# Two-layer transformer with self-attention, cross-attention and feed-forward over four batches

A Trainium2 kernel in raw Bass, and a series of changes to it. Each change is traced through the code, then its result is given.

`make_plan` builds one list of steps for 16 attention units, and each engine walks that list in order inside its own block, doing its share of each step. PE writes scores (`st`) into three banks, exponentials fill a ring of six `Pr` buffers, `pv` accumulates in `UB`, and for the first eight units `L` sums the softmax denominators in `LB`. The reciprocals from `rcp` travel through DRAM to `R`, GpSimd multiplies them into the `U` ring, and `wo` projects the result. The other PSUM results (`GENERAL` steps) rotate over three shared banks, and `LB` joins as a fourth after the last `rcp`. Explicit semaphores order the engines, among them `g_ready` and `g_free` per bank, `p_used` for the `Pr` ring, `u_ready` and `u_free` for `UB`, and completion counts for the DMAs.

## The inputs

The reference program's inputs, by name, type and shape:

~~~text
x: float32 [4, 256, 128]
ctx_768: float32 [4, 256, 96]
L0_xattn_Wq1: float32 [128, 1024]
L0_xattn_Wk1: float32 [128, 1024]
L0_xattn_Wv1: float32 [128, 1024]
L0_xattn_Wo1: float32 [1024, 128]
L0_xattn_bo1: float32 [128]
L0_xattn_Wq2: float32 [128, 1024]
L0_xattn_Wk2: float32 [96, 1024]
L0_xattn_Wv2: float32 [96, 1024]
L0_xattn_Wo2: float32 [1024, 128]
L0_xattn_bo2: float32 [128]
L0_xattn_Wp: float32 [128, 1024]
L0_xattn_bp: float32 [1024]
L0_xattn_W2: float32 [512, 128]
L0_xattn_b2: float32 [128]
L0_xattn_g1: float32 [128]
L0_xattn_be1: float32 [128]
L0_xattn_g2: float32 [128]
L0_xattn_be2: float32 [128]
L0_xattn_g3: float32 [128]
L0_xattn_be3: float32 [128]
L1_xattn_ln1_g: float32 [128]
L1_xattn_ln1_b: float32 [128]
L1_xattn_ln2_g: float32 [128]
L1_xattn_ln2_b: float32 [128]
L1_xattn_ln3_g: float32 [128]
L1_xattn_ln3_b: float32 [128]
L1_xattn_q1_w: float32 [128, 128]
L1_xattn_k1_w: float32 [128, 128]
L1_xattn_v1_w: float32 [128, 128]
L1_xattn_o1_w: float32 [128, 128]
L1_xattn_o1_b: float32 [128]
L1_xattn_q2_w: float32 [128, 128]
L1_xattn_k2_w: float32 [128, 96]
L1_xattn_v2_w: float32 [128, 96]
L1_xattn_o2_w: float32 [128, 128]
L1_xattn_o2_b: float32 [128]
L1_xattn_ff1_w: float32 [1024, 128]
L1_xattn_ff1_b: float32 [1024]
L1_xattn_ff2_w: float32 [128, 512]
L1_xattn_ff2_b: float32 [128]
~~~

## The kernel

This version passes the check below. Parts that the changes do not touch are left out, as marked.

~~~python
from contextlib import ExitStack
import numpy as np
import concourse.bass as bass
from concourse import mybir
F32 = mybir.dt.float32
F32R = mybir.dt.float32r
ALU = mybir.AluOpType
ACT = mybir.ActivationFunctionType
AX = mybir.AxisListType
NB, T, D, C, H = 4, 256, 128, 96, 16
DH0, DH1 = 64, 8
NCH = 4
EPS = 1e-5
LEVELS = 255.0
ROUND = 12582912.0
NS, NG, NP, RING = 3, 3, 6, 12
UNITS = 4 * NB
PAIRS = H // 2
L1W = ["q1", "k1", "v1", "o1", "q2", "o2", "k2", "v2"]
FULL = 6
SPLIT = {"q1": 0, "k1": 1, "q2": 2, "k2": 3}
def make_plan():
    plan = []
    def merge(main, side):
        n = max(len(main), 1)
        items = [(8.0 * i / n, 0, i, s) for i, s in enumerate(main)]
        items += [(pos, 1, i, s) for i, (pos, s) in enumerate(side)]
        plan.extend(s for *_, s in sorted(items, key=lambda x: x[:3]))
    def attention_inputs(u, side):
        if u >= UNITS:
            return
        if u < 8:
            for m in range(4):
                side += [(0.45 + 2 * m, ("k", u, m)), (0.95 + 2 * m, ("q", u, m))]
            side += [(2 * (i // 4) + (2.1, 2.7, 3.2, 3.5)[i % 4], ("smax", u, i)) for i in range(12)]
            side.append((5.95, ("mT", u, 0)))
            side += [(4.3, ("v", u, 0)), (6.3, ("v", u, 1))]
        elif u == 8:
            side += [(4.4 + 0.2 * i, ("smax", u, i)) for i in range(8)]
            side.append((6.1, ("mT", u, 0)))
            side.append((2.0, ("v", u, 0)))
        else:
            first, step = {9: (2.4, 0.25), 10: (1.0, 0.38)}.get(u, (0.2, 0.43))
            side += [(first + step * i, ("smax", u, i)) for i in range(16)]
            side.append((max(4.6, first + step * 9), ("mT", u, 0)))
            side.append((7.9, ("mT", u, 1)))
            side.append((1.0, ("v", u, 0)))
    def rest_of_inputs(u, side):
        if u <= 8:
            if u < 8:
                side += [((0.1, 0.7, 1.2, 1.5)[i % 4], ("smax", u, i)) for i in range(12, 16)]
            else:
                side += [(1.0 + 0.15 * (i - 8), ("smax", u, i)) for i in range(8, 16)]
            side.append((1.8 if u < 8 else 2.3, ("mT", u, 1)))
        if u < 8:
            side += [(0.4, ("v", u, 2)), (2.5, ("v", u, 3))]
    plan += [("ln", 0, 0), ("wsplit", 0, 1), ("xh", 0, 0), ("wsplit", 0, 0), ("hT", 0, 0), ("kpad", 0, 0)]
    plan += [("k", 0, 0), ("q", 0, 0), ("k", 0, 1), ("q", 0, 1), ("wsplit", 0, 2), ("ln", 0, 1), ("k", 0, 2), ("q", 0, 2)]
    plan += [("smax", 0, i) for i in range(4)] + [("xh", 0, 1), ("v", 0, 0)]
    plan += [("smax", 0, i) for i in range(4, 8)] + [("mT", 0, 0), ("hT", 0, 1), ("k", 0, 3), ("q", 0, 3), ("v", 0, 1)]
    plan += [("smax", 0, 8), ("smax", 0, 9), ("st", 0, 0), ("smax", 0, 10), ("st", 0, 1), ("smax", 0, 11)]
    for u in range(UNITS + 1):
        main, side = [], []
        if u < UNITS:
            for p in range(PAIRS):
                for jc in range(2):
                    if p + 1 < PAIRS:
                        main.append(("st", u, 2 * p + 2 + jc))
                    elif u + 1 < UNITS:
                        main.append(("st", u + 1, jc))
                if u < 8:
                    main.append(("pv", u, p))
                    if p % 2:
                        main.append(("L", u, p))
                elif p % 2:
                    main.append(("pv", u, p))
        if u < 2:
            side += [(2.7, ("ln", 0, u + 2)), (3.6, ("xh", 0, u + 2)), (4.7, ("hT", 0, u + 2))]
        rest_of_inputs(u, side)
        if u == 0:
            side += [(0.9, ("csplit", 0, 0)), (2.0, ("load", 1, 0))]
        if u == 1:
            side += [(1.2 + 2.0 * k, ("wsplit", 1, k)) for k in range(3)]
        if u == 2:
            side.append((2.0, ("load", 2, 0)))
        if u == 3:
            side += [(2.7, ("wsplit", 2, 0)), (2.8, ("load", 3, 0)), (6.3, ("qstat", 0, 0))]
        if u == 4:
            side.append((0.1, ("qscal", 0, 0)))
        if u in (4, 5):
            side += [((0.4, 2.4, 5.7, 7.0)[k], ("qw", 0, 4 * (u - 4) + k)) for k in range(4)]
        if u == 5:
            side.append((7.8, ("qsplit", 0, 0)))
        if u == 7:
            side.append((2.7, ("load", 4, 0)))
        if u == 9:
            side += [(1.0, ("qstat", 1, 0)), (3.0, ("qscal", 1, 0))]
        if u in (10, 11, 12):
            side += [((0.2, 1.4, 5.7, 7.0)[k], ("qw", 1, 4 * (u - 10) + k)) for k in range(4)]
        if u == 13:
            side.append((2.0, ("qsplit", 1, 0)))
        if 6 <= u <= 13:
            side.append((5.4 if u < 8 else 4.2 if u < 10 else 1.3, ("qk", u + 2, 0)))
        if u == 7:
            side += [(3.2, ("stack", 8, 0)), (6.6, ("stack", 8, 1)), (6.7, ("stack", 9, 2))]
        if 8 <= u <= 13:
            side.append((5.0 if u < 10 else 4.1, ("stack", u + 2, 0)))
        if 9 <= u <= 14:
            side.append((0.05, ("stack", u + 1, 1)))
        attention_inputs(u + 1, side)
        c = u - 1
        if 0 <= c < 8:
            side += [(0.3, ("rcp", c, 0)), (1.2, ("rread", c, 0)), (4.1, ("wo", c, 0))]
            k = 1 + c // 4
            side += [(4.7, ("ln", k, c % 4)), (5.5, ("xh", k, c % 4)), (6.5, ("hT", k, c % 4))]
        elif 8 <= c < UNITS:
            side += [(0.8, ("uT", c, 0)), (1.2, ("uT", c, 1)), (1.8, ("oT", c, 0)), (2.4, ("wo", c, 0))]
            k = 2 + c // 4
            at = 3.5 if u == 9 else 2.7
            side += [(at, ("ln", k, c % 4)), (at + 0.8, ("xh", k, c % 4)), (at + 2.0, ("hT", k, c % 4))]
        for layer, first, start in ((0, 6, 0.4), (1, 13, 5.4)):
            b = u - first
            if 0 <= b < NB:
                f = 4 * layer + b
                side += [(start + 0.01 * c4, ("ff1", f, c4)) for c4 in range(NCH)] + [(start + 1.4, ("ff2", f, 0))]
                if layer == 0:
                    at, gap = (2.1, 0.9) if u < 8 else (1.9, 0.7)
                    side += [(at, ("ln", 3, b)), (at + gap, ("xh", 3, b)), (at + 2 * gap, ("hT", 3, b))]
                else:
                    side.append((7.7, ("out", b, 0)))
        merge(main, side)
    return plan
GENERAL = {"q", "k", "smax", "mT", "v", "wo", "hT", "ff1", "ff2", "qk", "uT", "oT"}
def build(nc, x_in, ctx_in, w3_in, wo_in, wp_in, w2_in, l1_in, ff1_in, ff2_in, cols_in, rows_in, out):
    plan = make_plan()
    order, uses, n_of = {}, {}, {}
    in_bank, turn, banks = [0] * (NG + 1), 0, NG
    for s in plan:
        order[s] = n_of.get(s[0], 0)
        n_of[s[0]] = order[s] + 1
        if s[0] in GENERAL:
            k = turn % banks
            turn += 1
            uses[s] = (k, in_bank[k])
            in_bank[k] += 1
        elif s == ("rcp", 2 * NB - 1, 0):
            banks, turn = NG + 1, NG
    ctx = ExitStack()
    with ctx:
        def sb(name, shape, dt=F32, scope=ctx):
            return scope.enter_context(nc.sbuf_tensor(name, shape, dt))
        def sem(name):
            return ctx.enter_context(nc.semaphore(name))
        x = sb("x", [D, 2 * NB, D])
        hh = sb("h_hi", [D, NB, T], F32R)
        hl = sb("h_lo", [D, NB, T], F32R)
        hf = sb("h_full", [D, 2, T])
        chi = sb("ctx_hi", [C, NB * T], F32R)
        clo = sb("ctx_lo", [C, NB * T], F32R)
        Q1, Q2, K1, K2 = (sb(n, [D, H, T], F32R) for n in ("q_hi_lo", "q_hi_max", "k_hi_hi", "k_lo_one"))
        QS, KS = [Q1, Q2], [K1, K2]
        V = sb("v", [D, 2, H * DH0])
        Pr = [sb(f"p{i}", [D, 2 * T]) for i in range(NP)]
        U = sb("u", [D, RING, T])
        R = sb("r", [D, PAIRS, T])
        Rc = sb("r_rows", [D, T])
        Wo = [sb(f"wo{a}", [D, PAIRS, D]) for a in range(2)]
        stage = sb("stage", [D, 3, 1024])
        V1 = [w.rearrange("p (j h r) -> p j h r", j=2, h=H) for w in (stage[:, 2, :], V[:, 0, :])]
        Mt = [sb(f"m{i}", [8, T], F32R) for i in range(2)]
        negm = [sb(f"negmax{i}", [D, 2, 2, 8]) for i in range(2)]
        W2 = [sb("w2_0", [D, NCH, D]), None]
        cols = sb("cols", [D, 12 + 16])
        rows = sb("rows", [D, 6, D])
        gl = sb("gelu", [D, 2, T])
        xhat = sb("xhat", [D, 2, D])
        ident = sb("ident", [D, D])
        lsel = sb("l_select", [D, 4, 32])
        bst = sb("bn_stats", [D, 2, 6])
        mv = sb("bn_mv", [D, 2, 2])
# ... lines 181 to 198 left out
        F1 = stage[:, 0, :]
        Wf.append([sb("ff1_hi", [D, 1024], F32R), sb("ff1_lo", [D, 1024], F32R)])
        W2[1] = sb("w2_1", [D, NCH, D])
        cf = sb("ctx_full", [C, NB * T])
        on = sb("o_norm", [D, 2, D])
        oT = sb("o_t", [D, T])
        r_dram = [nc.dram_tensor(f"r_scratch{i}", [H, T], F32).ap() for i in range(2)]
        qk_dram = [nc.dram_tensor(f"qk_scratch{i}", [2, 2, DH1, H, T], F32).ap() for i in range(2)]
        pad_dram = nc.dram_tensor("pad_scratch", [2, 1, H, T], F32).ap()
        ps = [ctx.enter_context(nc.psum_tensor(f"bank{i}", [D, 512], F32)) for i in range(8)]
        SB, UB, LB, GB = ps[0:NS], ps[NS], ps[NS + 1], ps[NS + 2:8] + [ps[NS + 1]]
        g_ready = [sem(f"g_ready{i}") for i in range(NG + 1)]
        g_free = [sem(f"g_free{i}") for i in range(NG + 1)]
        hi_done = sem("hi_done")
        st_done = sem("st_done")
        exp_done = sem("exp_done")
        p_used = sem("p_used")
        u_ready, u_free = sem("u_ready"), sem("u_free")
        r_done = sem("r_done")
        r_put, r_got = sem("r_put"), sem("r_got")
        norm_done = sem("norm_done")
        ln_stats, ln_rstd = sem("ln_stats"), sem("ln_rstd")
        ln_applied, xb_done = sem("ln_applied"), sem("xb_done")
        h_split = sem("h_split")
        m_row = [sem(f"max_rows{i}") for i in range(2)]
        q_copied = [sem(f"q_copied{m}") for m in range(4)]
        k_copied = [sem(f"k_copied{m}") for m in range(4)]
        consts = sem("consts")
        q_padded, k_padded = sem("q_padded"), sem("k_padded")
        loaded = [sem(f"loaded{i}") for i in range(5)]
        w3_loaded = [sem(f"w{n}_loaded") for n in "qkv"]
        x_in_sem = sem("x_in")
        misc_in = sem("misc_in")
        cols_loaded = sem("cols_loaded")
        wo_loaded = sem("wo_loaded")
        c_in = sem("c_in")
        c_split = sem("c_split")
# ... lines 236 to 246 left out
        ff1_steps = [s for s in plan if s[0] == "ff1"]
        def filled(eng, s):
            k, n = uses[s]
            eng.wait_ge(g_ready[k], n + 1)
        def emptied(eng, s):
            k, n = uses[s]
            eng.wait_ge(g_free[k], n + 1)
        def st_four(eng, u, m):
            eng.wait_ge(st_done, 16 * u + 4 * (m + 1))
        def st_half(eng, u, half):
            eng.wait_ge(st_done, 16 * u + 8 * (half + 1))
        def st_through(eng, u):
            eng.wait_ge(st_done, 16 * (u + 1))
        hi_count = {s: 0 for s in plan}
        run = 0
        for s in plan:
            if s[0] in ("q", "k", "hT", "ff1", "qk"):
                run += 2 if s[0] in ("q", "k") else 1
            hi_count[s] = run
        def u_index(u, p):
            return 8 * u + p if u < 8 else 64 + 4 * (u - 8) + p // 2
        def u_end(u):
            return 8 * (u + 1) if u < 8 else 64 + 4 * (u - 7)
        def unit_of(idx):
            return idx // 8 if idx < 64 else 8 + (idx - 64) // 4
        def released(eng, n):
            if n < 128:
                eng.wait_ge(p_used, n // 4 + 1)
            else:
                eng.wait_ge(u_ready, 64 + (n - 128) // 4 + 1)
        def wait_stacked(eng, u, half):
            k = half if ("stack", u, 0) in order else 1
            done = sum(1 for s in plan if s[0] == "stack" and s[1] <= u and (s[1] - u) % 2 == 0 and (s[2] > 0) == k)
            eng.wait_ge(stacked[u % 2][k], 64 * done)
        def kdim(a):
            return D if a % 2 == 0 else C
        def heads(m, odd):
            return slice(4 * m + odd, 4 * m + odd + 3, 2)
        ROWS = [slice(0, 64), slice(64, 128)]
        def view3(ap, n):
            return ap.rearrange("p (a b) -> p a b", a=n)
        def split_weight(eng, s):
            _, a, i = s
            eng.wait_ge(w_hi, order[s] + 1)
            if a < 2:
                r = D if i == 0 else kdim(a)
                hi, lo = (W3[a][k][0:r, i, :] for k in range(2))
                src = stage[0:r, i, :]
            else:
                hi, lo, src = Wf[0][0][:, :], Wf[0][1][:, :], stage[:, 0, :]
            eng.tensor_tensor(lo, src, hi.bitcast(F32), ALU.subtract).then_inc(w_lo[a > 0], 1)
        def split_done(eng, s):
            eng.wait_ge(w_lo[s[1] > 0], order[s] + 1 - 3 * (s[1] > 0))
        block = ctx.enter_context(nc.Block())
        @block.sync
        def _(sp):
            def load_attn(a):
                for k in (1, 0, 2):
                    r = D if k == 0 else kdim(a)
                    sp.dma_start(stage[0:r, k, :], w3_in[a][k]).then_inc(w3_loaded[k], 16)
            sp.dma_start(x[:, 0:2, :], x_in[:, 0:2, :]).then_inc(x_in_sem, 16)
            sp.dma_start(cols[:, :], cols_in).then_inc(cols_loaded, 16)
            load_attn(0)
            sp.dma_start(rows[:, :, :], rows_in.partition_broadcast(D)).then_inc(misc_in, 16)
            sp.dma_start(x[:, 2:8, :], x_in[:, 2:8, :]).then_inc(misc_in, 16)
            sp.dma_start(R[0:C, 0:4, :].rearrange("p a b -> p (a b)"), ctx_in).then_inc(c_in, 16)
            for a in range(2):
                sp.dma_start(Wo[a][:, :, :], wo_in[a]).then_inc(wo_loaded, 16)
            for s in plan:
                name, u, i = s
                if name == "load":
                    if u == 1:
                        sp.wait_ge(w_lo[0], 3)
                        load_attn(1)
                    elif u == 2:
                        sp.wait_ge(w_lo[1], 3)
                        sp.dma_start(stage[:, 0, :], wp_in).then_inc(loaded[2], 16)
                        sp.dma_start(W2[0][:, :, :], w2_in).then_inc(loaded[2], 16)
                    elif u == 3:
                        filled(sp, ("k", 3, 3))
                        filled(sp, ("v", 3, 3))
                        sp.dma_start(L1[:, 0:FULL, :], l1_in[0]).then_inc(loaded[3], 16)
                        sp.dma_start(L1[0:C, FULL:8, :], l1_in[1]).then_inc(loaded[3], 16)
                    elif u == 4:
                        filled(sp, ("k", 7, 3))
                        filled(sp, ("v", 7, 3))
                        sp.wait_ge(w_lo[1], 4)
                        sp.dma_start(F1, ff1_in).then_inc(loaded[4], 16)
                        sp.dma_start(W2[1][:, :, :], ff2_in).then_inc(loaded[4], 16)
                        sp.dma_start(cf[:, :], ctx_in).then_inc(loaded[4], 16)
                elif name == "kpad":
                    sp.wait_ge(k_padded, 1)
                    for one in range(2):
                        for half in range(2):
                            sp.dma_start(pad_dram[one, :, 8 * half:8 * half + 8, :],
                                         K2[65 - one:66 - one, 0:H:2, :].bitcast(F32)).then_inc(pad_put, 16)
                elif name == "rcp":
                    sp.wait_ge(r_done, u + 1)
                    if u >= 2:
                        sp.wait_ge(r_got, 32 * (u - 1))
                    by_head = r_dram[u % 2].rearrange("(k c) i -> c k i", c=4)
                    for c in range(4):
                        sp.dma_start(by_head[c], Rc[32 * c:32 * c + 4, :]).then_inc(r_put, 16)
                elif name == "rread":
                    sp.wait_ge(r_put, 64 * (u + 1))
                    if u >= 1:
                        sp.wait_ge(norm_done, 2 * u)
# ... lines 354 to 356 left out
                    for a in range(2):
                        sp.dma_start(R[64 * a:64 * a + 64, :, :],
                                     by_side[a].partition_broadcast(64)).then_inc(r_got, 16)
                elif name in ("q", "k") and u < 8:
                    if u >= 1:
                        st_four(sp, u - 1, i)
                    for odd in range(2):
                        sp.wait_ge(hi_done, hi_count[s] - 1 + odd)
                        hs, own, other = heads(i, odd), ROWS[odd], ROWS[1 - odd]
                        if name == "q":
                            sp.dma_start(Q2[own, hs, :].bitcast(F32), Q1[own, hs, :].bitcast(F32)).then_inc(q_copied[i], 16)
                        else:
                            sp.dma_start(K1[other, hs, :].bitcast(F32), K1[own, hs, :].bitcast(F32)).then_inc(k_copied[i], 16)
                elif name == "mT":
                    emptied(sp, s)
                    sp.wait_ge(q_padded, 1)
                    if u >= 1:
                        st_half(sp, u - 1 if u < 8 else max(u - 2, 7), i)
                    dst = Q2 if u < 8 else QS[u % 2]
                    for odd in range(2):
                        row = (64, 0)[odd] if u < 8 else C
                        sp.dma_start(dst[row:row + 1, 8 * i + odd:8 * i + odd + 7:2, :].bitcast(F32),
                                     Mt[i][4 * odd:4 * odd + 4, :].bitcast(F32)).then_inc(m_row[i], 16)
                elif name == "qk":
                    emptied(sp, s)
                    if order[s] >= 2:
                        for half in range(2):
                            wait_stacked(sp, u - 2, half)
                    for w in range(2):
                        for s_, part in enumerate((QKh, QKl)):
                            sp.dma_start(qk_dram[u % 2][w, s_].rearrange("d h i -> h d i"),
# ... lines 388 to 408 left out
                elif name == "out":
                    emptied(sp, ("ff2", 4 + u, 0))
                    sp.dma_start(out[:, 2 * u:2 * u + 2, :], x[:, 2 * u:2 * u + 2, :]).then_inc(out_done, 16)
            sp.wait_ge(out_done, 16 * NB)
        @block.gpsimd
        def _(g):
            chain, zeroes, quantized = [0], [0], [0]
            def link(ins):
                ins.then_inc(pool, 1)
                chain[0] += 1
                g.wait_ge(pool, chain[0])
# ... lines 420 to 429 left out
            def quantize(w, j):
                r, n = w.shape
                sc = lambda k: qs[0:r, k, j:j + 1]
                t = stage[0:r, 1, 0:n]
                link(g.tensor_scalar(t, w, sc(8), ROUND, ALU.mult, ALU.add))
                link(g.tensor_scalar(t, t, -ROUND, sc(3), ALU.add, ALU.max))
                link(g.tensor_scalar(t, t, sc(4), sc(2), ALU.min, ALU.mult))
                link(g.tensor_tensor(t, t, w, ALU.subtract))
                g.tensor_tensor(w, w, t, ALU.add).then_inc(q_quant, 1)
                g.wait_ge(q_quant, quantized[0] + 1)
                quantized[0] += 1
            for s in plan:
                name, u, i = s
                if name == "wsplit" and u > 0:
                    split_weight(g, s)
                    split_done(g, s)
                elif name == "rread":
                    g.wait_ge(r_got, 32 * (u + 1))
                    g.wait_ge(u_free, u_end(u))
                    for half in range(2):
                        at = (8 * u + 4 * half) % RING
                        g.tensor_tensor(U[:, at:at + 4, :], U[:, at:at + 4, :],
                                        R[:, 4 * half:4 * half + 4, :], ALU.mult).then_inc(norm_done, 1)
                        g.wait_ge(norm_done, 2 * u + half + 1)
                elif name == "ln":
                    n = order[s]
                    g.wait_ge(ln_stats, n + 1)
                    link(g.tensor_scalar(rs0[:, :], mv[:, :, 1], EPS, None, ALU.add))
                    g.tensor_tensor(rs[:, :], rs0[:, :], mhalf[:, :], ALU.pow).then_inc(ln_rstd, 1)
                    g.wait_ge(ln_rstd, n + 1)
# ... lines 460 to 475 left out
                elif name == "qstat":
                    g.wait_ge(q_stats, u + 1)
                    g.partition_all_reduce(qs[:, 1, :], qs[:, 0, :], D, bass.bass_isa.ReduceOp.max).then_inc(q_all, 1)
                    g.wait_ge(q_all, u + 1)
                elif name == "qw":
# ... lines 481 to 487 left out
                elif name == "v" and u in (8, 9):
                    if u == 8:
                        g.wait_ge(w_lo[1], 3)
                    else:
                        g.wait_ge(u_ready, u_end(7))
                    w = V1[u % 2]
                    link(g.memset(w[:, :, :, DH1:32], 0.0))
# ... lines 495 to 498 left out
        def _(act):
            for s in plan:
# ... lines 501 to 504 left out
                if name == "wsplit":
# ... lines 506 to 512 left out
                    else:
                        filled(act, ("k", 3, 3))
                        filled(act, ("v", 3, 3))
                        dst, src = Wf[0][0][:, :], stage[:, 0, :]
                    act.activation(dst, src, ACT.Copy).then_inc(w_hi, 1)
                elif name in ("q", "k"):
                    filled(act, s)
# ... lines 520 to 529 left out
                elif name == "v":
                    if u >= 8:
                        filled(act, s)
                        if u >= 9:
                            act.wait_ge(u_ready, u_end(u - 2))
                        for jc in range(2):
                            ins = act.activation(V1[u % 2][:, jc, :, 0:DH1],
                                                 bank[:, jc * D:jc * D + D].rearrange("p (h d) -> p h d", d=DH1), ACT.Copy)
                        ins.then_inc(free, 1)
                    elif i % 2 == 0:
                        filled(act, s)
                        if u >= 1:
                            act.wait_ge(u_ready, u_index(u - 1, 4 * (i // 2) + 3) + 1)
                        act.activation(V[:, i % 2, 512 * (i // 2):512 * (i // 2) + 512], bank[:, :], ACT.Copy)\
                           .then_inc(free, 1)
# ... lines 545 to 551 left out
                elif name == "pv":
                    n = u_index(u, i)
                    act.wait_ge(u_ready, n + 1)
                    if n >= RING:
                        w = unit_of(n - RING)
                        filled(act, ("wo", w, 0) if w < 8 else ("uT", w, 1))
                    act.activation(U[:, n % RING, :], UB[:, 0:T], ACT.Copy).then_inc(u_free, 1)
                elif name == "hT":
                    filled(act, s)
# ... lines 561 to 585 left out
        def _(v):
            chain = [0]
            def link(ins):
                ins.then_inc(dve, 1)
                chain[0] += 1
                v.wait_ge(dve, chain[0])
            for odd in range(2):
                ins = v.memset(Q2[ROWS[1 - odd], odd:H:2, :].bitcast(F32), 0.0)
            ins.then_inc(q_padded, 1)
            for s in plan:
                name, u, i = s
# ... lines 597 to 626 left out
                elif name == "v":
                    if u < 8 and i % 2 == 1:
                        filled(v, s)
                        if u >= 1:
                            v.wait_ge(u_ready, u_index(u - 1, 4 * (i // 2) + 3) + 1)
                        v.tensor_copy(V[:, i % 2, 512 * (i // 2):512 * (i // 2) + 512], bank[:, :]).then_inc(free, 1)
                elif name == "rcp":
                    v.wait_ge(p_used, 4 * (u + 1))
                    if u >= 1:
                        v.wait_ge(r_put, 64 * u)
                    v.reciprocal(Rc[:, :], LB[:, 0:T]).then_inc(r_done, 1)
                elif name == "wo":
                    filled(v, s)
                    b = u % 4
                    v.wait_ge(xb_done, order[("xh", [0, 1, 3, 4][u // 4], b)] + 1)
                    v.tensor_tensor(x[:, 2 * b:2 * b + 2, :], view3(bank[:, 0:T], 2), x[:, 2 * b:2 * b + 2, :],
                                    ALU.add).then_inc(free, 1)
                elif name == "ff2":
                    filled(v, s)
                    b = u % 4
                    v.wait_ge(xb_done, order[("xh", 2 + 3 * (u // 4), b)] + 1)
                    v.tensor_tensor(x[:, 2 * b:2 * b + 2, :], view3(bank[:, 0:T], 2), x[:, 2 * b:2 * b + 2, :],
                                    ALU.add).then_inc(free, 1)
                elif name == "ln":
                    if u == 0:
# ... lines 652 to 664 left out
                    v.bn_aggr(mv[:, 1, :], bst[:, 1, :]).then_inc(ln_stats, 1)
                elif name == "xh":
                    n = order[s]
                    v.wait_ge(ln_stats, n + 1)
                    v.wait_ge(ln_rstd, n + 1)
                    if n:
                        filled(v, hT_steps[n - 1])
                    for t in range(2):
                        ins = v.tensor_scalar(xhat[:, t, :], x[:, 2 * i + t, :], mv[:, t, 0:1], rs[:, t:t + 1],
                                              ALU.subtract, ALU.mult)
                    ins.then_inc(ln_applied, 1)
                elif name == "hT":
                    v.wait_ge(hi_done, hi_count[s])
                    n = order[s]
                    dst = hf1[:, i, :] if u == 3 else hf[:, n % 2, :]
                    if n:
                        v.wait_ge(h_split, n)
                    v.tensor_scalar(dst, bank[:, 0:T], cols[:, 2 * u:2 * u + 1], cols[:, 2 * u + 1:2 * u + 2],
                                    ALU.mult, ALU.add).then_inc(free, 1)
                    emptied(v, s)
                    v.tensor_tensor(hl[:, i, :], dst, hh[:, i, :].bitcast(F32), ALU.subtract).then_inc(h_split, 1)
                elif name == "ff1":
                    v.wait_ge(hi_done, hi_count[s])
                    layer = u // 4
                    if u >= 1:
                        filled(v, ("ff2", u - 1, 0))
                        v.wait_ge(qk_put, 64 * (u if u < NB else 2 * NB))
                    v.scalar_tensor_tensor(gT[:, i, :], bank[:, T:2 * T], cols[:, 12 + 8 * layer + i:13 + 8 * layer + i],
                                           gl[:, i % 2, :], ALU.add, ALU.mult).then_inc(free, 1)
                elif name == "qk":
                    v.wait_ge(hi_done, hi_count[s])
# ... lines 696 to 720 left out
                elif name == "qscal":
# ... lines 722 to 730 left out
                    link(v.tensor_scalar(qs[:, 3, 0:8], qs[:, 4, 8:16], -ROUND, -1.0, ALU.add, ALU.mult))
                    v.tensor_scalar(qs[:, 4, 0:8], qs[:, 3, 0:8], LEVELS, None, ALU.add).then_inc(q_scal, 1)
                elif name == "qsplit":
                    v.wait_ge(q_quant, 8 if u == 0 else 20)
# ... lines 735 to 745 left out
        def _(pe):
            def claim(s):
                k, n = uses[s]
                if n:
                    pe.wait_ge(g_free[k], n)
                elif k == NG:
                    pe.wait_ge(r_done, 8)
                return GB[k]
            def three(dst, w, m, k, start=True, stop=True):
                pe.matmul(dst, w[0], m[0], start=start, stop=False, skip_group_check=True)
                pe.matmul(dst, w[1], m[0], start=False, stop=False, skip_group_check=True)
                return pe.matmul(dst, w[0], m[1], start=False, stop=stop, skip_group_check=True)
            pe.wait_ge(consts, 1)
            for s in plan:
# ... lines 760 to 763 left out
                if name in ("q", "k"):
# ... lines 765 to 771 left out
                    else:
                        pe.wait_ge(h_split, order[("hT", a, b)] + 1)
                        src = [hh[:, b, :], hl[:, b, :]]
                    rk = C if of_ctx else D
# ... lines 776 to 801 left out
                elif name == "v":
                    b = u % 4
                    if u < 8:
# ... lines 805 to 807 left out
                        if a == 0:
                            pe.wait_ge(h_split, order[("hT", 0, b)] + 1)
                            keys = [w[:, b, jc * D:jc * D + D] for w in (hh, hl)]
                        else:
# ... lines 812 to 815 left out
                    else:
                        pe.wait_ge(q_quant, 8)
                        j = L1W.index("v1" if u < 12 else "v2")
                        if u < 12:
                            pe.wait_ge(h_split, order[("hT", 3, b)] + 1)
                        else:
                            pe.wait_ge(loaded[4], 48)
# ... lines 823 to 828 left out
                elif name == "st":
                    n, p, jc = order[s], i // 2, i % 2
                    if n >= NS:
                        pe.wait_ge(exp_done, n - NS + 1)
                    pe.wait_ge(m_row[p // 4], 32 * (u + 1))
                    bank = SB[n % NS]
                    if u < 8:
                        pe.wait_ge(k_padded, 2)
                        pe.wait_ge(q_padded, 1)
                        emptied(pe, ("q", u, p // 2))
                        emptied(pe, ("k", u, p // 2))
# ... lines 840 to 850 left out
                elif name == "pv":
                    n = u_index(u, i)
                    bank = UB
                    if n:
                        pe.wait_ge(u_free, n)
                    pe.wait_ge(exp_done, order[("st", u, 2 * i + 1)] + 1)
                    if u < 8:
                        emptied(pe, ("v", u, 2 * (i // 4)))
# ... lines 859 to 865 left out
                    else:
                        emptied(pe, ("v", u, 0))
                        pe.wait_ge(zeroed, 1 if u == 8 else 2)
                        for jc in range(2):
                            for c in range(4):
                                h = 4 * (i // 2) + c
                                pr = Pr[order[("st", u, 2 * (h // 2) + jc)] % NP]
                                ins = pe.matmul(bank[32 * c:32 * c + 32, 0:T], V1[u % 2][:, jc, h, :],
                                                pr[:, (h % 2) * T:(h % 2) * T + T], start=(jc == 0), stop=(jc == 1),
                                                tile_position=(0, 32 * c))
                    ins.then_inc(u_ready, 1)
                elif name == "L":
                    k = i // 2
                    if k == 0 and u >= 1:
                        pe.wait_ge(r_done, u)
                    for jc in range(2):
                        for c in range(4):
                            h = 4 * k + c
                            pr = Pr[order[("st", u, 2 * (h // 2) + jc)] % NP]
                            ins = pe.matmul(LB[32 * c:32 * c + 32, 0:T], lsel[:, k, :], pr[:, (h % 2) * T:(h % 2) * T + T],
                                            start=(k == 0 and jc == 0), stop=(k == 3 and jc == 1),
                                            tile_position=(0, 32 * c))
                    ins.then_inc(p_used, 1)
                elif name == "wo":
                    if u < 8:
                        pe.wait_ge(wo_loaded, 32)
                        pe.wait_ge(norm_done, 2 * (u + 1))
                        for t in range(2):
                            for p in range(PAIRS):
                                ins = pe.matmul(bank[:, t * D:t * D + D], U[:, (8 * u + p) % RING, t * D:t * D + D],
                                                Wo[u // 4][:, p, :], start=(p == 0), stop=(p == PAIRS - 1))
                    else:
                        emptied(pe, ("oT", u, 0))
                        j = L1W.index("o1" if u < 12 else "o2")
                        for t in range(2):
                            ins = pe.matmul(bank[:, t * D:t * D + D], oT[:, t * D:t * D + D], L1[:, j, :],
                                            start=True, stop=True)
                    ins.then_inc(ready, 1)
                elif name == "hT":
                    pe.wait_ge(ln_applied, order[s] + 1)
                    for t in range(2):
                        ins = pe.transpose(bank[:, t * D:t * D + D], xhat[:, t, :], ident[:, :])
                    ins.then_inc(ready, 1)
                elif name == "ff1":
                    layer, b = u // 4, u % 4
                    pe.wait_ge(h_split, order[("hT", 2 + 3 * layer, b)] + 1)
                    if layer == 0:
                        split_done(pe, ("wsplit", 2, 0))
# ... lines 914 to 931 left out
                elif name == "qk":
                    b, cross = u % 4, u >= 12
                    pe.wait_ge(q_split, 1)
                    pe.wait_ge(h_split, order[("hT", 4 if cross else 3, b)] + 1)
                    for half, nm in ((0, "q2" if cross else "q1"), (1, "k2" if cross else "k1")):
                        r = C if nm == "k2" else D
# ... lines 938 to 953 left out
def kernel(**inputs):
# ... lines 955 to 977 left out
    t = {n: nc.dram_tensor("in_" + n, w.shape, F32, kind="ExternalInput").ap() for n, w in arrays.items()}
    out = nc.dram_tensor("out", (D, 2 * NB, D), F32, kind="ExternalOutput").ap()
# ... lines 980 to 986 left out
~~~

## The check

Each version is built for the chip and then run in the instruction-level simulator with its race detector on. The run must end, and the outputs must be finite and agree with the reference within bounds. A version can fail by a data race (a PSUM bank conflict among them), a semaphore race, a deadlock, NaN or inf, wrong values, a read of memory that it has not written, or a refusal by the build. The simulator fills memory that was never written with NaN and refuses most reads of bytes that still belong to an earlier tile.

## Change 1, to the kernel above

~~~diff
--- before.py
+++ after.py
@@ -110,9 +110,9 @@
         attention_inputs(u + 1, side)
         c = u - 1
         if 0 <= c < 8:
-            side += [(0.3, ("rcp", c, 0)), (1.2, ("rread", c, 0)), (4.1, ("wo", c, 0))]
+            side += [(0.7, ("rcp", c, 0)), (1.6, ("rread", c, 0)), (4.5, ("wo", c, 0))]
             k = 1 + c // 4
-            side += [(4.7, ("ln", k, c % 4)), (5.5, ("xh", k, c % 4)), (6.5, ("hT", k, c % 4))]
+            side += [(4.9, ("ln", k, c % 4)), (5.6, ("xh", k, c % 4)), (6.5, ("hT", k, c % 4))]
         elif 8 <= c < UNITS:
             side += [(0.8, ("uT", c, 0)), (1.2, ("uT", c, 1)), (1.8, ("oT", c, 0)), (2.4, ("wo", c, 0))]
             k = 2 + c // 4
@@ -134,17 +134,18 @@
 def build(nc, x_in, ctx_in, w3_in, wo_in, wp_in, w2_in, l1_in, ff1_in, ff2_in, cols_in, rows_in, out):
     plan = make_plan()
     order, uses, n_of = {}, {}, {}
-    in_bank, turn, banks = [0] * (NG + 1), 0, NG
+    in_bank, turn, last_denominators = [0] * (NG + 1), 0, 1
     for s in plan:
         order[s] = n_of.get(s[0], 0)
         n_of[s[0]] = order[s] + 1
         if s[0] in GENERAL:
-            k = turn % banks
-            turn += 1
+            late = last_denominators < 0
+            k = turn % (NG + late)
+            turn = turn + 1
             uses[s] = (k, in_bank[k])
             in_bank[k] += 1
-        elif s == ("rcp", 2 * NB - 1, 0):
-            banks, turn = NG + 1, NG
+        elif s == ("rcp", 7, 0):
+            last_denominators, turn = -1, NG
     ctx = ExitStack()
     with ctx:
         def sb(name, shape, dt=F32, scope=ctx):
@@ -212,10 +213,12 @@
         hi_done = sem("hi_done")
         st_done = sem("st_done")
         exp_done = sem("exp_done")
+        p_added = sem("p_added")
         p_used = sem("p_used")
         u_ready, u_free = sem("u_ready"), sem("u_free")
         r_done = sem("r_done")
-        r_put, r_got = sem("r_put"), sem("r_got")
+        r_put = sem("r_put")
+        r_got = sem("r_got")
         norm_done = sem("norm_done")
         ln_stats, ln_rstd = sem("ln_stats"), sem("ln_rstd")
         ln_applied, xb_done = sem("ln_applied"), sem("xb_done")
@@ -369,10 +372,17 @@
                             sp.dma_start(K1[other, hs, :].bitcast(F32), K1[own, hs, :].bitcast(F32)).then_inc(k_copied[i], 16)
                 elif name == "mT":
                     emptied(sp, s)
-                    sp.wait_ge(q_padded, 1)
-                    if u >= 1:
-                        st_half(sp, u - 1 if u < 8 else max(u - 2, 7), i)
-                    dst = Q2 if u < 8 else QS[u % 2]
+                    if u < 8:
+                        sp.wait_ge(q_padded, 1)
+                        if u >= 1:
+                            st_half(sp, u - 1, i)
+                        dst = Q2
+                    else:
+                        if u >= 10:
+                            st_half(sp, u - 2, i)
+                        else:
+                            st_half(sp, 7, i)
+                        dst = QS[u % 2]
                     for odd in range(2):
                         row = (64, 0)[odd] if u < 8 else C
                         sp.dma_start(dst[row:row + 1, 8 * i + odd:8 * i + odd + 7:2, :].bitcast(F32),
@@ -440,7 +450,12 @@
                 quantized[0] += 1
             for s in plan:
                 name, u, i = s
-                if name == "wsplit" and u > 0:
+                if name == "pv" and u < 8:
+                    g.wait_ge(u_ready, u_index(u, i) + 1)
+                    first, second = (Pr[order[("st", u, 2 * i + jc)] % NP][:, :] for jc in range(2))
+                    g.tensor_tensor(first, first, second, ALU.add).then_inc(p_added, 1)
+                    g.wait_ge(p_added, order[s] + 1)
+                elif name == "wsplit" and u > 0:
                     split_weight(g, s)
                     split_done(g, s)
                 elif name == "rread":
@@ -878,13 +893,12 @@
                     k = i // 2
                     if k == 0 and u >= 1:
                         pe.wait_ge(r_done, u)
-                    for jc in range(2):
-                        for c in range(4):
-                            h = 4 * k + c
-                            pr = Pr[order[("st", u, 2 * (h // 2) + jc)] % NP]
-                            ins = pe.matmul(LB[32 * c:32 * c + 32, 0:T], lsel[:, k, :], pr[:, (h % 2) * T:(h % 2) * T + T],
-                                            start=(k == 0 and jc == 0), stop=(k == 3 and jc == 1),
-                                            tile_position=(0, 32 * c))
+                    pe.wait_ge(p_added, 8 * u + i + 1)
+                    for c in range(4):
+                        h = 4 * k + c
+                        pr = Pr[order[("st", u, 2 * (h // 2))] % NP]
+                        ins = pe.matmul(LB[32 * c:32 * c + 32, 0:T], lsel[:, k, :], pr[:, (h % 2) * T:(h % 2) * T + T],
+                                        start=(k == 0), stop=(k == 3), tile_position=(0, 32 * c))
                     ins.then_inc(p_used, 1)
                 elif name == "wo":
                     if u < 8:
~~~

GpSimd now adds the second `Pr` buffer of each pair into the first after `pv`, `L` multiplies only that sum, the per-unit steps from `rcp` to `xh` come later, and the bank choice and `mT` waits are rewritten. Two things are to be checked: whether each in-place add falls between the `pv` reads and the `L` read, and whether GpSimd's waits in plan order never form a cycle with PE.

`pv` on PE reads both `Pr` buffers of pair `i`, and its last matmul carries `ins.then_inc(u_ready, 1)`. GpSimd waits for `u_ready` at `u_index(u, i) + 1` before it writes `first`. The TensorE page of the Trainium skill states that matmuls complete in program order, so those reads are over. For `L` at `i = 2k + 1`, the wait for `8 * u + i + 1` covers the adds of pairs `2k` and `2k + 1`, exactly the two it reads. `p_used` therefore also follows GpSimd's read of `second`.

Each `pv` stands before its `L` in the plan. GpSimd's `rread` of unit `u - 1` stands at 1.6 in unit `u`; it needs `rcp` at 0.7, which needs `p_used` at `4 * u`, already given by the preceding unit's last `L`. Act's copy of pair 4, main step 16 of 28 at 4.57, needs `wo` at 4.5. Score `16u + 2p + 3` reuses the buffer of score `16u + 2p - 3`, whose `L` stands earlier.

Banks still rotate modulo 3, then 4, and `mT` waits for unit 7, 7, 8 at units 8, 9, 10. These waits all point backward in the plan.

Verdict: it passes the check.

Result: the version passed the check.

## Change 2, to the kernel above

~~~diff
--- before.py
+++ after.py
@@ -13,7 +13,7 @@
 EPS = 1e-5
 LEVELS = 255.0
 ROUND = 12582912.0
-NS, NG, NP, RING = 3, 3, 6, 12
+NS, NG, NP, RING = 3, 3, 8, 12
 UNITS = 4 * NB
 PAIRS = H // 2
 L1W = ["q1", "k1", "v1", "o1", "q2", "o2", "k2", "v2"]
@@ -110,9 +110,9 @@
         attention_inputs(u + 1, side)
         c = u - 1
         if 0 <= c < 8:
-            side += [(0.3, ("rcp", c, 0)), (1.2, ("rread", c, 0)), (4.1, ("wo", c, 0))]
+            side += [(0.7, ("rcp", c, 0)), (1.5, ("rread", c, 0)), (4.5, ("wo", c, 0))]
             k = 1 + c // 4
-            side += [(4.7, ("ln", k, c % 4)), (5.5, ("xh", k, c % 4)), (6.5, ("hT", k, c % 4))]
+            side += [(4.9, ("ln", k, c % 4)), (5.6, ("xh", k, c % 4)), (6.5, ("hT", k, c % 4))]
         elif 8 <= c < UNITS:
             side += [(0.8, ("uT", c, 0)), (1.2, ("uT", c, 1)), (1.8, ("oT", c, 0)), (2.4, ("wo", c, 0))]
             k = 2 + c // 4
@@ -154,7 +154,7 @@
         x = sb("x", [D, 2 * NB, D])
         hh = sb("h_hi", [D, NB, T], F32R)
         hl = sb("h_lo", [D, NB, T], F32R)
-        hf = sb("h_full", [D, 2, T])
+        hf = sb("h_full", [D, T])
         chi = sb("ctx_hi", [C, NB * T], F32R)
         clo = sb("ctx_lo", [C, NB * T], F32R)
         Q1, Q2, K1, K2 = (sb(n, [D, H, T], F32R) for n in ("q_hi_lo", "q_hi_max", "k_hi_hi", "k_lo_one"))
@@ -164,7 +164,7 @@
         U = sb("u", [D, RING, T])
         R = sb("r", [D, PAIRS, T])
         Rc = sb("r_rows", [D, T])
-        Wo = [sb(f"wo{a}", [D, PAIRS, D]) for a in range(2)]
+        Wo = sb("wo", [D, PAIRS, D])
         stage = sb("stage", [D, 3, 1024])
         V1 = [w.rearrange("p (j h r) -> p j h r", j=2, h=H) for w in (stage[:, 2, :], V[:, 0, :])]
         Mt = [sb(f"m{i}", [8, T], F32R) for i in range(2)]
@@ -212,6 +212,7 @@
         hi_done = sem("hi_done")
         st_done = sem("st_done")
         exp_done = sem("exp_done")
+        p_added = sem("p_added")
         p_used = sem("p_used")
         u_ready, u_free = sem("u_ready"), sem("u_free")
         r_done = sem("r_done")
@@ -310,8 +311,7 @@
             sp.dma_start(rows[:, :, :], rows_in.partition_broadcast(D)).then_inc(misc_in, 16)
             sp.dma_start(x[:, 2:8, :], x_in[:, 2:8, :]).then_inc(misc_in, 16)
             sp.dma_start(R[0:C, 0:4, :].rearrange("p a b -> p (a b)"), ctx_in).then_inc(c_in, 16)
-            for a in range(2):
-                sp.dma_start(Wo[a][:, :, :], wo_in[a]).then_inc(wo_loaded, 16)
+            sp.dma_start(Wo[:, :, :], wo_in[0]).then_inc(wo_loaded, 16)
             for s in plan:
                 name, u, i = s
                 if name == "load":
@@ -327,6 +327,9 @@
                         filled(sp, ("v", 3, 3))
                         sp.dma_start(L1[:, 0:FULL, :], l1_in[0]).then_inc(loaded[3], 16)
                         sp.dma_start(L1[0:C, FULL:8, :], l1_in[1]).then_inc(loaded[3], 16)
+                    elif u == 5:
+                        filled(sp, ("wo", 3, 0))
+                        sp.dma_start(Wo[:, :, :], wo_in[1]).then_inc(wo_loaded, 16)
                     elif u == 4:
                         filled(sp, ("k", 7, 3))
                         filled(sp, ("v", 7, 3))
@@ -440,7 +443,12 @@
                 quantized[0] += 1
             for s in plan:
                 name, u, i = s
-                if name == "wsplit" and u > 0:
+                if name == "pv" and u < 8:
+                    g.wait_ge(u_ready, u_index(u, i) + 1)
+                    first, second = (Pr[order[("st", u, 2 * i + jc)] % NP][:, :] for jc in range(2))
+                    g.tensor_tensor(first, first, second, ALU.add).then_inc(p_added, 1)
+                    g.wait_ge(p_added, order[s] + 1)
+                elif name == "wsplit" and u > 0:
                     split_weight(g, s)
                     split_done(g, s)
                 elif name == "rread":
@@ -676,7 +684,7 @@
                 elif name == "hT":
                     v.wait_ge(hi_done, hi_count[s])
                     n = order[s]
-                    dst = hf1[:, i, :] if u == 3 else hf[:, n % 2, :]
+                    dst = hf1[:, i, :] if u == 3 else hf[:, :]
                     if n:
                         v.wait_ge(h_split, n)
                     v.tensor_scalar(dst, bank[:, 0:T], cols[:, 2 * u:2 * u + 1], cols[:, 2 * u + 1:2 * u + 2],
@@ -878,22 +886,21 @@
                     k = i // 2
                     if k == 0 and u >= 1:
                         pe.wait_ge(r_done, u)
-                    for jc in range(2):
-                        for c in range(4):
-                            h = 4 * k + c
-                            pr = Pr[order[("st", u, 2 * (h // 2) + jc)] % NP]
-                            ins = pe.matmul(LB[32 * c:32 * c + 32, 0:T], lsel[:, k, :], pr[:, (h % 2) * T:(h % 2) * T + T],
-                                            start=(k == 0 and jc == 0), stop=(k == 3 and jc == 1),
-                                            tile_position=(0, 32 * c))
+                    pe.wait_ge(p_added, 8 * u + i + 1)
+                    for c in range(4):
+                        h = 4 * k + c
+                        pr = Pr[order[("st", u, 2 * (h // 2))] % NP]
+                        ins = pe.matmul(LB[32 * c:32 * c + 32, 0:T], lsel[:, k, :], pr[:, (h % 2) * T:(h % 2) * T + T],
+                                        start=(k == 0), stop=(k == 3), tile_position=(0, 32 * c))
                     ins.then_inc(p_used, 1)
                 elif name == "wo":
                     if u < 8:
-                        pe.wait_ge(wo_loaded, 32)
+                        pe.wait_ge(wo_loaded, 16 * (u // 4 + 1))
                         pe.wait_ge(norm_done, 2 * (u + 1))
                         for t in range(2):
                             for p in range(PAIRS):
                                 ins = pe.matmul(bank[:, t * D:t * D + D], U[:, (8 * u + p) % RING, t * D:t * D + D],
-                                                Wo[u // 4][:, p, :], start=(p == 0), stop=(p == PAIRS - 1))
+                                                Wo[:, p, :], start=(p == 0), stop=(p == PAIRS - 1))
                     else:
                         emptied(pe, ("oT", u, 0))
                         j = L1W.index("o1" if u < 12 else "o2")
~~~

GpSimd adds `Pr` pairs so that `L` reads one buffer per pair, `NP` becomes 8, `hf` and `Wo` keep one buffer each with a second `Wo` load under `load`, and the steps from `rcp` to `xh` come later. Two things are to be checked: whether each in-place `Pr` add is ordered between `pv` and `L`, and whether `wo_loaded` reaches every count that `wo` waits for.

GpSimd's add waits for `u_ready` at `u_index(u, i) + 1`, which the last matmul of that `pv` raises, and PE's matmuls complete in program order. `L` at `i` waits for `p_added` at `8 * u + i + 1`; for unit 0 and `i = 1` that is 2, the adds of pairs 0 and 1. With eight buffers the index `% NP` is the same on both engines, so each add lies between `pv` and `L`.

`wo_loaded` gains 16 from `sp.dma_start(Wo[:, :, :], wo_in[0])` ahead of the plan. The other 16 are under `elif u == 5` of SP's `load`. `make_plan` places `load` steps only for 1, 2, 3 and 4, in units 0, 2, 3 and 7, so that branch is never entered.

Units 0 to 3 ask for `16 * (u // 4 + 1)` = 16 and proceed. `("wo", 4, 0)`, at 4.5 in unit 5, asks for 32 against 16, and PE parks. `("pv", 5, 4)`, at 4.57, stands behind it, so `u_ready` stays at 44. GpSimd's add and Act's copy for that pair both need 45, and DVE's `wo` needs the fill PE has not made. Every engine stops.

Verdict: it deadlocks.

Result: the version deadlocked.

~~~text
DeadlockException: Deadlock detected!
simulate(): machine quiescent with 6 timeline(s) still parked — deadlock:
  Core 0: PE is stuck at I-8075 (EventSemaphore, just before kernel.py:902): wo_loaded (Sem148) is 16 and must be >= 32. Everything found on this core that adds to it has run; SP I-60 (DMACopy, kernel.py:314) is the last in program order.
  Core 0: SP is stuck at I-442 (DMACopy, kernel.py:370): hi_done (Sem108) is 114 and must be >= 115. ACT I-2258 (Activation, kernel.py:531) would add 1, but comes 5 instructions after I-2251, where ACT is stuck; 77 more instructions would add to it.
[cut]
~~~

## Change 3, to the kernel above

~~~diff
--- before.py
+++ after.py
@@ -13,7 +13,7 @@
 EPS = 1e-5
 LEVELS = 255.0
 ROUND = 12582912.0
-NS, NG, NP, RING = 3, 3, 6, 12
+NS, NG, NP, RING = 3, 3, 8, 12
 UNITS = 4 * NB
 PAIRS = H // 2
 L1W = ["q1", "k1", "v1", "o1", "q2", "o2", "k2", "v2"]
@@ -68,10 +68,12 @@
                         main.append(("st", u, 2 * p + 2 + jc))
                     elif u + 1 < UNITS:
                         main.append(("st", u + 1, jc))
+                if p == 0 and 1 <= u <= 8:
+                    main.append(("L", u - 1, PAIRS - 1))
+                elif p % 2 == 0 and 1 <= p and u < 8:
+                    main.append(("L", u, p - 1))
                 if u < 8:
                     main.append(("pv", u, p))
-                    if p % 2:
-                        main.append(("L", u, p))
                 elif p % 2:
                     main.append(("pv", u, p))
         if u < 2:
@@ -86,7 +88,7 @@
         if u == 3:
             side += [(2.7, ("wsplit", 2, 0)), (2.8, ("load", 3, 0)), (6.3, ("qstat", 0, 0))]
         if u == 4:
-            side.append((0.1, ("qscal", 0, 0)))
+            side += [(0.1, ("qscal", 0, 0)), (5.4, ("load", 5, 0))]
         if u in (4, 5):
             side += [((0.4, 2.4, 5.7, 7.0)[k], ("qw", 0, 4 * (u - 4) + k)) for k in range(4)]
         if u == 5:
@@ -110,9 +112,9 @@
         attention_inputs(u + 1, side)
         c = u - 1
         if 0 <= c < 8:
-            side += [(0.3, ("rcp", c, 0)), (1.2, ("rread", c, 0)), (4.1, ("wo", c, 0))]
+            side += [(0.7, ("rcp", c, 0)), (1.5, ("rread", c, 0)), (4.5, ("wo", c, 0))]
             k = 1 + c // 4
-            side += [(4.7, ("ln", k, c % 4)), (5.5, ("xh", k, c % 4)), (6.5, ("hT", k, c % 4))]
+            side += [(4.9, ("ln", k, c % 4)), (5.6, ("xh", k, c % 4)), (6.5, ("hT", k, c % 4))]
         elif 8 <= c < UNITS:
             side += [(0.8, ("uT", c, 0)), (1.2, ("uT", c, 1)), (1.8, ("oT", c, 0)), (2.4, ("wo", c, 0))]
             k = 2 + c // 4
@@ -154,7 +156,7 @@
         x = sb("x", [D, 2 * NB, D])
         hh = sb("h_hi", [D, NB, T], F32R)
         hl = sb("h_lo", [D, NB, T], F32R)
-        hf = sb("h_full", [D, 2, T])
+        hf = sb("h_full", [D, T])
         chi = sb("ctx_hi", [C, NB * T], F32R)
         clo = sb("ctx_lo", [C, NB * T], F32R)
         Q1, Q2, K1, K2 = (sb(n, [D, H, T], F32R) for n in ("q_hi_lo", "q_hi_max", "k_hi_hi", "k_lo_one"))
@@ -164,7 +166,7 @@
         U = sb("u", [D, RING, T])
         R = sb("r", [D, PAIRS, T])
         Rc = sb("r_rows", [D, T])
-        Wo = [sb(f"wo{a}", [D, PAIRS, D]) for a in range(2)]
+        Wo = sb("wo", [D, PAIRS, D])
         stage = sb("stage", [D, 3, 1024])
         V1 = [w.rearrange("p (j h r) -> p j h r", j=2, h=H) for w in (stage[:, 2, :], V[:, 0, :])]
         Mt = [sb(f"m{i}", [8, T], F32R) for i in range(2)]
@@ -212,6 +214,7 @@
         hi_done = sem("hi_done")
         st_done = sem("st_done")
         exp_done = sem("exp_done")
+        p_added = sem("p_added")
         p_used = sem("p_used")
         u_ready, u_free = sem("u_ready"), sem("u_free")
         r_done = sem("r_done")
@@ -310,8 +313,7 @@
             sp.dma_start(rows[:, :, :], rows_in.partition_broadcast(D)).then_inc(misc_in, 16)
             sp.dma_start(x[:, 2:8, :], x_in[:, 2:8, :]).then_inc(misc_in, 16)
             sp.dma_start(R[0:C, 0:4, :].rearrange("p a b -> p (a b)"), ctx_in).then_inc(c_in, 16)
-            for a in range(2):
-                sp.dma_start(Wo[a][:, :, :], wo_in[a]).then_inc(wo_loaded, 16)
+            sp.dma_start(Wo[:, :, :], wo_in[0]).then_inc(wo_loaded, 16)
             for s in plan:
                 name, u, i = s
                 if name == "load":
@@ -327,6 +329,9 @@
                         filled(sp, ("v", 3, 3))
                         sp.dma_start(L1[:, 0:FULL, :], l1_in[0]).then_inc(loaded[3], 16)
                         sp.dma_start(L1[0:C, FULL:8, :], l1_in[1]).then_inc(loaded[3], 16)
+                    elif u == 5:
+                        filled(sp, ("wo", 3, 0))
+                        sp.dma_start(Wo[:, :, :], wo_in[1]).then_inc(wo_loaded, 16)
                     elif u == 4:
                         filled(sp, ("k", 7, 3))
                         filled(sp, ("v", 7, 3))
@@ -676,7 +681,7 @@
                 elif name == "hT":
                     v.wait_ge(hi_done, hi_count[s])
                     n = order[s]
-                    dst = hf1[:, i, :] if u == 3 else hf[:, n % 2, :]
+                    dst = hf1[:, i, :] if u == 3 else hf[:, :]
                     if n:
                         v.wait_ge(h_split, n)
                     v.tensor_scalar(dst, bank[:, 0:T], cols[:, 2 * u:2 * u + 1], cols[:, 2 * u + 1:2 * u + 2],
@@ -878,22 +883,21 @@
                     k = i // 2
                     if k == 0 and u >= 1:
                         pe.wait_ge(r_done, u)
-                    for jc in range(2):
-                        for c in range(4):
-                            h = 4 * k + c
-                            pr = Pr[order[("st", u, 2 * (h // 2) + jc)] % NP]
-                            ins = pe.matmul(LB[32 * c:32 * c + 32, 0:T], lsel[:, k, :], pr[:, (h % 2) * T:(h % 2) * T + T],
-                                            start=(k == 0 and jc == 0), stop=(k == 3 and jc == 1),
-                                            tile_position=(0, 32 * c))
+                    pe.wait_ge(p_added, 8 * u + i + 1)
+                    for c in range(4):
+                        h = 4 * k + c
+                        pr = Pr[order[("st", u, 2 * (h // 2))] % NP]
+                        ins = pe.matmul(LB[32 * c:32 * c + 32, 0:T], lsel[:, k, :], pr[:, (h % 2) * T:(h % 2) * T + T],
+                                        start=(k == 0), stop=(k == 3), tile_position=(0, 32 * c))
                     ins.then_inc(p_used, 1)
                 elif name == "wo":
                     if u < 8:
-                        pe.wait_ge(wo_loaded, 32)
+                        pe.wait_ge(wo_loaded, 16 * (u // 4 + 1))
                         pe.wait_ge(norm_done, 2 * (u + 1))
                         for t in range(2):
                             for p in range(PAIRS):
                                 ins = pe.matmul(bank[:, t * D:t * D + D], U[:, (8 * u + p) % RING, t * D:t * D + D],
-                                                Wo[u // 4][:, p, :], start=(p == 0), stop=(p == PAIRS - 1))
+                                                Wo[:, p, :], start=(p == 0), stop=(p == PAIRS - 1))
                     else:
                         emptied(pe, ("oT", u, 0))
                         j = L1W.index("o1" if u < 12 else "o2")
~~~

`L` moves later and reads one `Pr` buffer per pair after waiting on `p_added`, `NP` becomes 8, `hf` and `Wo` become single buffers with `Wo` reloaded at `("load", 5, 0)`, and several steps shift. Two things are to be checked: whether `p_added` reaches each awaited count with the pair's sum in the first buffer, and whether the `Wo` reload follows its last read for the first attention.

`p_added` is a new name, and the diff uses it on two lines: `p_added = sem("p_added")` and PE's `pe.wait_ge(p_added, 8 * u + i + 1)`. GpSimd's branch chain is untouched: it gets no add of `Pr` pairs and no `then_inc(p_added, 1)`. The count stays 0.

The reload of `Wo` stands at 5.4 in unit 4, behind `("wo", 3, 0)` at 4.5, and SP first waits `filled(sp, ("wo", 3, 0))`. That count comes from the last matmul of `wo`, and matmuls complete in program order, so the first attention's reads are over. `("wo", 4, 0)` then asks for 32, which the two loads supply. This place holds.

The first `L` is `("L", 0, 1)`, placed after scores 6 and 7 of unit 0. It asks for `8 * 0 + 1 + 1` = 2 against 0, and PE parks for good. `("pv", 0, 2)` stands behind it, so `u_ready` stops at 2 while Act's copy of that pair needs 3, and SP's closing wait on `out_done` cannot be met. A second fault lies behind the first: `L` would read only the unsummed first buffer, half the keys, but no matmul of `L` ever starts.

Verdict: it deadlocks.

Result: the version deadlocked.

~~~text
DeadlockException: Deadlock detected!
simulate(): machine quiescent with 26 timeline(s) still parked — deadlock:
  Core 0: PE is stuck at I-5262 (Matmult, kernel.py:890): p_added (Sem111) is 0 and must be >= 2. Nothing found on this core adds to it.
  Core 0: SP is stuck at I-122 (DMACopy, kernel.py:374): hi_done (Sem108) is 22 and must be >= 23. ACT I-1437 (Activation, kernel.py:528) would add 1, but comes 1 instruction after I-14
~~~
